# A change to a kernel

A Trainium2 kernel in raw Bass. Each change is traced through the code before it is run; then its result is given, and at the end why.

## The inputs

From the reference program:

~~~python
kernel_name = 'mk_adj_preln_d4_adj_r2_dc1f47'
~~~

The reference program's inputs, by name, type and shape:

~~~text
x: float32 [16, 512, 256]
adj: float32 [16, 512, 512]
L0_gnn_W1: float32 [512, 256]
L0_gnn_b1: float32 [512]
L0_gnn_gamma: float32 [512]
L0_gnn_beta: float32 [512]
L0_gnn_W2: float32 [256, 512]
L0_gnn_b2: float32 [256]
L1_gnn_Wv: float32 [256, 256]
L1_gnn_bv: float32 [256]
L1_gnn_aw: float32 [512, 1]
L1_gnn_ab: float32 [1]
L1_gnn_Wk: float32 [3, 256, 256]
L1_gnn_bk: float32 [3, 256]
L2_gnn_Wp: float32 [8, 256, 32]
L2_gnn_bp: float32 [8, 32]
L2_gnn_C: float32 [8, 32, 32]
L3_gnn_kernel: float32 [256, 256]
~~~

## The kernel

This version passes the check below. Parts that the changes do not touch are left out, as marked.

~~~python
from contextlib import ExitStack
import concourse.bass as bass
from concourse import mybir
F32 = mybir.dt.float32
F32R = mybir.dt.float32r
ALU = mybir.AluOpType
ACT = mybir.ActivationFunctionType
P = 128
EPS = 1e-5
SLOPE = 0.2
class Signal:
    def __init__(self, sem, per, step=1):
        self.sem, self.per, self.step = sem, per, step
    def after(self, g, k, ago=0):
        return g.turn * (self.per * self.step) + (k - (g.delay + ago) * self.per) * self.step
class Chain(Signal):
    def begin(self):
        self.n = 0
    def link(self, instruction):
        self.n += 1
        instruction.then_inc(self.sem, 1)
    def end(self):
        assert self.n == self.per, (self.n, self.per)
class Graph:
    def __init__(self, turn, delay):
        self.turn, self.delay = turn, delay
    def index(self):
        return self.turn - self.delay
    def exists(self, graphs):
        return not isinstance(self.turn, int) or 0 <= self.index() < graphs
def seen(g, ago):
    return not isinstance(g.turn, int) or g.index() >= ago
def run_turn(b, graphs, steps):
    for delay, step, *which in steps:
        g = Graph(b, delay)
        if g.exists(graphs):
            step(g, *which)
def graph_layers(nc, x, adj, adjT, W1T, b1, gamma, beta, W2T, b2, WvT, bv, aw, ab, Wk, bk, Wp, bp, CT, K3, out):
    G, N, D = x.shape
    NT, DT = N // P, D // P
    DH = W1T.shape[1]
    HT_ = DH // P
    HEADS = 2 * 4
    KH = D // HEADS
    UNITS = 2 * NT
    assert NT == 4 and DT == 2 and KH == 32 and DH == 512
    with ExitStack() as ctx:
        def sb(name, shape, dt=F32):
            return ctx.enter_context(nc.sbuf_tensor(name, shape, dt))
        def sem(name):
            return ctx.enter_context(nc.semaphore(name))
# ... lines 52 to 54 left out
        rows = sb("rows", [P, NT, N])
# ... lines 56 to 58 left out
        hf = sb("hf", [P, NT, D])
# ... lines 60 to 65 left out
        xp_n = sb("xp_n", [P, NT, D])
# ... lines 67 to 71 left out
        y_part = att[:, 1, 0:2].rearrange("p t (u d) -> p (t u) d", d=D)
        xh_t = sb("xh_t", [P, 2, N])
        exp_s = lambda i: hf[:, 2 * (i % 2):2 * (i % 2) + 2].rearrange("p t d -> p (t d)")
        w1 = sb("w1", [P, 2, DT, DH], F32R)
        w2 = sb("w2", [P, 2, HT_, D], F32R)
        wk = sb("wk", [P, 2, DT, 2 * D], F32R)
        wq = sb("wq", [P, 2, DT, D], F32R)
        v1 = sb("v1", [P, 2, DT, P], F32R)
        wp = sb("wp", [P, 2, DT, D], F32R)
        k3 = sb("k3", [P, 2, DT, D], F32R)
        ct = sb("ct", [P, DT, P])
        sel = sb("sel", [P, P], F32R)
        rowb = sb("rowb", [P, 2, D], F32R)
        b1_bc = sb("b1_bc", [P, DH])
        b2_bc = sb("b2_bc", [P, D])
        v2_bc = sb("v2_bc", [P, D])
        ident = sb("ident", [P, P])
        prm = sb("prm", [P, 24])
        gam_c, bet_c, bp_c = prm[:, 0:4], prm[:, 4:8], prm[:, 8:10]
        aw_c, bv_c, ab_c, bva = prm[:, 10:14], prm[:, 14:16], prm[:, 16:17], prm[:, 17:19]
        cst, asum = prm[:, 19:20], prm[:, 20:22]
        mhalf = sb("mhalf", [P, 4])
        cnt = sb("cnt", [P, NT])
        be = sb("be", [P, NT])
        dsum = sb("dsum", [P, NT])
        dmax = sb("dmax", [P, NT])
        dn = sb("dn", [P, NT])
        si = sb("si", [P, 2, NT])
        rs = sb("rs", [P, NT])
        bns_f = sb("bns_f", [P, NT, 6])
        mean_f = sb("mean_f", [P, 3, NT])
        tmp_f = sb("tmp_f", [P, 2, NT])
        var_f = sb("var_f", [P, 3, NT])
        rstd_f = sb("rstd_f", [P, 3, NT])
# ... lines 106 to 109 left out
        rstd_b = sb("rstd_b", [P, 2, NT])
        msum = sb("msum", [P, NT])
        mask = sb("mask", [P, NT])
        ring_f = [ctx.enter_context(nc.psum_tensor(f"ring_f{i}", [P, N], F32)) for i in range(3)]
        ring_b = [ctx.enter_context(nc.psum_tensor(f"ring_b{i}", [P, 2, N], F32)) for i in range(2)]
        pv_acc = ctx.enter_context(nc.psum_tensor("pv_acc", [P, N], F32))
        T_M, T_U, T_CONV, T_ZT, T_XW, T_M2, T_Y, T_HT, T_SJ, T_Q, T_TT, T_R, T_X2 = (
            0, 2, 4, 8, 12, 14, 16, 18, 20, 21, 25, 29, 31)
        FRONT_TILES = 33
        H_M, H_U, H_ZT, H_XW, H_M2, H_HT, H_Q, H_TT, H_R = 0, 2, 4, 8, 10, 12, 14, 18, 22
        B_HT, B_XP, B_XC, B_XN, B_S, B_OT, B_TT, B_O = 0, 1, 2, 3, 4, 20, 21, 22
        BACK_TILES = 23
        def back_bank(tile):
            return (tile + (tile >= B_OT)) % 2
        def drained_at(tile):
            return tile + 1 if tile < T_SJ else tile
        def back_drained_at(tile):
            return {B_HT: 1, B_XC: 2, B_OT: 19, B_TT: 20}.get(tile, tile - B_S + 3)
        STACK_LOADS = 3 * 4
        STACK = 3 * KH
# ... lines 130 to 136 left out
        stored = Signal(sem("stored"), 1, 16)
        inc_made = Signal(sem("inc_made"), 2)
        var_made = Signal(sem("var_made"), 3)
        normed = Signal(sem("normed"), 2)
        h_hi_made = Signal(sem("h_hi_made"), 1)
        z_made = Signal(sem("z_made"), NT)
        si_made = Signal(sem("si_made"), 2)
        max_made = Signal(sem("max_made"), NT)
        trans_made = Signal(sem("trans_made"), NT)
        drained = Signal(sem("drained"), FRONT_TILES - 1)
        var_b_made = Signal(sem("var_b_made"), 2)
        normed_b = Signal(sem("normed_b"), 2)
        x_kept = Signal(sem("x_kept"), 1)
        xp_hi_made = Signal(sem("xp_hi_made"), 1)
        mask_made = Signal(sem("mask_made"), 1)
        drained_b = Signal(sem("drained_b"), 20)
        dve_f = Chain(sem("dve_f"), 18)
        dve_b = Chain(sem("dve_b"), 6)
        h_made = Signal(sem("h_made"), 2)
        hi_made = Signal(sem("hi_made"), 24)
        relu_made = Signal(sem("relu_made"), NT)
        exp_made = Signal(sem("exp_made"), NT)
        h_b_made = Signal(sem("h_b_made"), 2)
# ... lines 160 to 169 left out
        full = Signal(sem("full"), FRONT_TILES)
# ... lines 171 to 173 left out
        const_made = sem("const_made")
        set_dve = sem("set_dve")
        set_pe = sem("set_pe")
        set_act = sem("set_act")
        PARAM_LOADS = 20
        SET_FIRST = 25
        SET_DONE = 42
        BE_LINK = 5
        stage, stage2 = att[:].rearrange("p a h n -> p (a h n)"), hb[:].rearrange("p t d -> p (t d)")
        staged = lambda a: a.rearrange("p (t n) -> p t n", t=2)
        weights = ((w1, staged(stage[:, 0:1024])), (wk[:, :, :, 0:D], staged(stage[:, 2048:2560])),
                   (wk[:, :, :, D:2 * D], staged(stage[:, 2560:3072])), (wq, staged(stage[:, 3072:3584])),
                   (wp, staged(stage[:, 3584:4096])), (k3, staged(stage2[:, 0:512])))
        block = ctx.enter_context(nc.Block())
        def all_turns(engine, turn):
            for b in (-1, 0, 1, 2):
                turn(b)
            with engine.Fori(3, G - 1) as b:
                turn(b)
            for b in (G - 1, G, G + 1):
                turn(b)
        @block.sync
        def _(sp):
            nat = lambda a: a.rearrange("(t p) n -> p t n", p=P)
            def load_x(g):
                sp.dma_start(x_in[:], nat(x[g.index()])).then_inc(x_loaded.sem, 16)
            def load_adj(g):
                sp.dma_start(adj_n[:], nat(adj[g.index()])).then_inc(adj_loaded.sem, 16)
            def load_wrow(g):
                sp.dma_start(wrow[:], adj[g.index()][0:1, :].broadcast_to([P, N])).then_inc(wrow_loaded.sem, 16)
            def load_adjt(g):
                sp.dma_start(rows[:], nat(adjT[g.index()])).then_inc(adjt_loaded.sem, 16)
            def load_at(g):
                sp.dma_start(at[:], nat(adjT[g.index()])).then_inc(at_loaded.sem, 16)
# ... lines 208 to 236 left out
            def stack(dst, src, part, group, loaded):
                for h in range(4):
                    sp.dma_start(
                        dst[32 * group:32 * group + 32, h:HEADS:4, :].bitcast(F32),
                        src[32 * h:32 * h + 32, part, :].rearrange("p (t n) -> p t n", t=2).bitcast(F32),
                    ).then_inc(loaded.sem, 16)
# ... lines 243 to 258 left out
            def next_x(g):
                if seen(g, 1):
                    sp.wait_ge(xh_sum.sem, xh_sum.after(g, 1, ago=1))
                    load_x(g)
            def next_wrow(g):
                if seen(g, 1):
                    sp.wait_ge(drained.sem, drained.after(g, drained_at(T_CONV), ago=1))
                    load_wrow(g)
            def next_adj(g):
                if seen(g, 1):
                    sp.wait_ge(trans_made.sem, trans_made.after(g, NT, ago=1))
                    load_adj(g)
            def next_adjt(g):
                if seen(g, 1):
                    sp.wait_ge(full.sem, full.after(g, T_TT + NT, ago=1))
                    load_adjt(g)
            def next_at(g):
                if seen(g, 1):
                    sp.wait_ge(full_b.sem, full_b.after(g, B_TT + 1, ago=1))
                    load_at(g)
            def store(g):
                sp.wait_ge(y_made.sem, y_made.after(g, 1))
                sp.dma_start(nat(out[g.index()]), xb[:]).then_inc(stored.sem, 16)
            def turn(b):
                run_turn(b, G, (
                    (-1, next_x), (-1, next_adjt), (-1, next_wrow), (-1, next_adj), (0, next_at), (1, store),
                    (0, stack_p), (0, stack_c),
                ))
# ... lines 287 to 295 left out
            def rstd(g, k):
                pool.wait_ge(var_made.sem, var_made.after(g, k + 1))
                pool.tensor_tensor(rstd_f[:, k], var_f[:, k], mhalf[:], ALU.pow).then_inc(rstd_made.sem, 1)
            def rstd_back(g, k):
                pool.wait_ge(var_b_made.sem, var_b_made.after(g, k + 1))
                pool.tensor_tensor(rstd_b[:, k], var_b[:, k], mhalf[:], ALU.pow).then_inc(rstd_b_made.sem, 1)
            def f_norm0(g):
                rstd(g, 0)
            def f_h0(g):
                pool.wait_ge(h_hi_made.sem, h_hi_made.after(g, 1))
                pool.tensor_tensor(m1[:, 1], hf[:], m1[:, 0].bitcast(F32), ALU.subtract)\
                    .then_inc(h_lo_made.sem, 1)
# ... lines 308 to 316 left out
            def f_rstd1(g):
                rstd(g, 1)
            def f_rstd2(g):
                rstd(g, 2)
            def k_rstd2(g):
                rstd_back(g, 0)
            def k_rstd3(g):
                rstd_back(g, 1)
            def k_xp(g):
                pool.wait_ge(xp_hi_made.sem, xp_hi_made.after(g, 1))
                pool.tensor_tensor(xp_s[:, 1], att[:, 0, 0:2].rearrange("p t n -> p (t n)"),
                                   xp_s[:, 0].bitcast(F32), ALU.subtract).then_inc(xp_lo_made.sem, 1)
            def k_y(g):
                pool.wait_ge(copied_b.sem, copied_b.after(g, 3))
                pool.tensor_tensor(xb[:], y_part, xb[:], ALU.add).then_inc(y_made.sem, 1)
            def turn(b):
                run_turn(b, G, (
                    (2, k_y), (1, k_xp), (0, f_sum), (0, f_rstd2), (-1, f_norm0), (-1, f_h0), (1, k_rstd3),
                    (0, k_rstd2), (-1, f_rstd1),
                ))
            all_turns(pool, turn)
        @block.scalar
        def _(act):
            def set_up():
                act.wait_ge(par_loaded, 16 * PARAM_LOADS)
                for w, src in weights:
                    act.activation(w[:, 0], src, ACT.Copy).then_inc(set_act, 1)
            def hi(g, tile, dst):
                act.wait_ge(full.sem, full.after(g, tile + 1))
                act.activation(dst, ring_f[tile % 3][:], ACT.Copy).then_inc(hi_made.sem, 1)
            def hi_scaled(g, k, tile, dst_of):
                act.wait_ge(full.sem, full.after(g, tile + 1))
                for i in range(2):
                    t = 2 * k + i
                    ins = act.activation(dst_of(t), ring_f[tile % 3][:, i * D:(i + 1) * D], ACT.Copy,
                                         scale=be[:, t:t + 1])
                ins.then_inc(hi_made.sem, 1)
            def relu_h(g, k):
                act.wait_ge(normed.sem, normed.after(g, k + 1))
                act.activation(hf[:], hf[:], ACT.Relu).then_inc(h_made.sem, 1)
            def f_m(g):
                act.wait_ge(dve_f.sem, dve_f.after(g, BE_LINK))
                for k in range(2):
                    hi_scaled(g, k, T_M + k, lambda t: m2[:, 0, t * D:(t + 1) * D])
            def f_u(g):
                for c in range(2):
                    hi(g, T_U + c, uz[:, 0, c * N:(c + 1) * N])
            def f_conv1(g):
                if not seen(g, 1):
                    set_up()
                for i in range(NT):
                    act.wait_ge(drained.sem, drained.after(g, drained_at(T_CONV + i)))
                    act.activation(rows[:, i], rows[:, i], ACT.Relu).then_inc(relu_made.sem, 1)
            def f_zT(g):
                for k in range(HT_):
                    hi(g, T_ZT + k, uz[:].rearrange("p a n -> p (a n)")[:, k * N:(k + 1) * N])
            def f_xw(g, k):
                hi(g, T_XW + k, m1[:, 0, 2 * k:2 * k + 2].rearrange("p t d -> p (t d)"))
            def f_m2(g):
                for k in range(2):
                    hi_scaled(g, k, T_M2 + k, lambda t: m2[:, 0, t * D:(t + 1) * D])
            def f_hT(g):
                for c in range(2):
                    hi(g, T_HT + c, uz[:, 0, c * N:(c + 1) * N])
            def f_exp(g, i):
                if i == 0:
                    act.wait_ge(si_made.sem, si_made.after(g, 2))
                    act.wait_ge(full.sem, full.after(g, T_SJ + 1))
                act.activation(rows[:, i], ring_f[T_SJ % 3][:], ACT.Exp, bias=si[:, 0, i:i + 1], scale=1.0)
                if i >= 2:
                    act.wait_ge(max_made.sem, max_made.after(g, i - 1))
                act.activation(exp_s(i), ring_f[T_SJ % 3][:], ACT.Exp, bias=si[:, 1, i:i + 1],
                               scale=SLOPE).then_inc(exp_made.sem, 1)
            def f_q(g, i):
                tile = T_Q + i
                act.wait_ge(full.sem, full.after(g, tile + 1))
                act.activation(m1[:, 0, i], ring_f[tile % 3][:, 0:D], ACT.Copy).then_inc(hi_made.sem, 1)
            def f_tt(g):
                for j in range(NT):
                    hi(g, T_TT + j, inc_n[:, j])
            def f_r(g, k):
                hi(g, T_R + k, m2[:, 0, k * 2 * D:(k + 1) * 2 * D])
            pair = lambda tile: ring_b[back_bank(tile)]
            def k_norm2(g):
                act.wait_ge(normed_b.sem, normed_b.after(g, 1))
                act.activation(hb[:], hb[:], ACT.Relu).then_inc(h_b_made.sem, 1)
            def k_hT(g):
                act.wait_ge(full_b.sem, full_b.after(g, B_HT + 1))
                act.activation(xc_s[:, 0], pair(B_HT)[:].rearrange("p t n -> p (t n)"), ACT.Copy)\
                   .then_inc(hi_b_made.sem, 1)
            def k_xp(g):
                act.wait_ge(full_b.sem, full_b.after(g, B_XP + 1))
                for c in range(2):
                    ins = act.activation(att[:, 0, c], pair(B_XP)[:, c], ACT.Identity, bias=bp_c[:, c:c + 1],
                                         scale=1.0)
                ins.then_inc(copied_b.sem, 1)
            def k_xc(g):
                act.wait_ge(full_b.sem, full_b.after(g, B_XC + 1))
                act.activation(xc_s[:, 0], pair(B_XC)[:].rearrange("p t n -> p (t n)"), ACT.Copy)\
                   .then_inc(hi_b_made.sem, 1)
                act.wait_ge(full_b.sem, full_b.after(g, B_XN + 1))
                act.activation(xp_n[:].rearrange("p t d -> p (t d)"), pair(B_XN)[:].rearrange("p t n -> p (t n)"),
                               ACT.Copy).then_inc(copied_b.sem, 1)
            def xh_copy(g, part):
                act.wait_ge(pv_made.sem, pv_made.after(g, 4 * part + 4))
                act.activation(xh_t[:, part], pv_acc[:], ACT.Copy).then_inc(xh_copied.sem, 1)
            def k_unit(g, u):
                for half in range(2):
                    act.wait_ge(drained_b.sem, drained_b.after(g, back_drained_at(B_S + 2 * u + half)))
                    v = att[:, u % 2, 2 * half:2 * half + 2]
                    act.activation(v, v, ACT.Tanh).then_inc(tanh_made.sem, 1)
                if u == 4:
                    xh_copy(g, 0)
            def k_outT(g):
                xh_copy(g, 1)
            def k_norm3(g):
                act.wait_ge(normed_b.sem, normed_b.after(g, 2))
                for i in range(NT):
                    ins = act.activation(hb[:, i], hb[:, i], ACT.Relu, accum_out=msum[:, i:i + 1])
                ins.then_inc(h_b_made.sem, 1)
            def k_ax(g):
                act.wait_ge(full_b.sem, full_b.after(g, B_TT + 1))
                act.activation(stk_c[:, 0:2], pair(B_TT)[:], ACT.Copy).then_inc(hi_b_made.sem, 1)
            def k_out(g):
                act.wait_ge(full_b.sem, full_b.after(g, B_O + 1))
                act.wait_ge(mask_made.sem, mask_made.after(g, 1))
                for i in range(NT):
                    ins = act.activation(y_part[:, i], pair(B_O)[:, i // 2, (i % 2) * D:(i % 2) * D + D], ACT.Relu,
                                         scale=mask[:, i:i + 1])
                ins.then_inc(copied_b.sem, 1)
            def f_h0(g):
                relu_h(g, 0)
            def f_norm1(g):
                relu_h(g, 1)
            def turn(b):
                run_turn(b, G, (
                    (0, f_m), (2, k_ax), (0, f_u), (1, k_norm2), (0, f_conv1), (1, k_hT), (2, k_out), (0, f_zT),
                    (1, k_xp), (0, f_xw, 0), (0, f_xw, 1), (1, k_xc), (0, f_m2), (0, f_norm1), (0, f_hT),
                    (1, k_unit, 0), (0, f_exp, 0), (0, f_q, 0), (1, k_unit, 1), (0, f_exp, 1), (1, k_unit, 2),
                    (0, f_exp, 2), (0, f_exp, 3), (1, k_unit, 3), (1, k_unit, 4), (0, f_q, 1), (0, f_q, 2),
                    (0, f_q, 3), (0, f_tt), (1, k_unit, 5), (1, k_unit, 6), (1, k_unit, 7), (0, f_r, 0), (0, f_r, 1),
                    (-1, f_h0), (1, k_outT), (1, k_norm3),
                ))
            all_turns(act, turn)
        @block.vector
        def _(dve):
            n_set = [0]
            def step(ins, now=False):
                n_set[0] += 1
                ins.then_inc(set_dve, 1)
                if now:
                    dve.wait_ge(set_dve, n_set[0])
            def split(dst_hi, dst_lo, src):
                step(dve.tensor_copy(dst_hi, src), now=True)
                step(dve.tensor_tensor(dst_lo, src, dst_hi.bitcast(F32), ALU.subtract))
            def weight_lo(k):
                w, src = weights[k]
                dve.wait_ge(set_act, k + 1)
                step(dve.tensor_tensor(w[:, 1], src, w[:, 0].bitcast(F32), ALU.subtract))
            def bias_row(k, src, tmp):
                step(dve.tensor_copy(rowb[0:1, k], src[0:1]), now=True)
                step(dve.tensor_copy(tmp[32:33], src[32:33]), now=True)
                step(dve.tensor_tensor(rowb[32:33, k], src[32:33], tmp[32:33].bitcast(F32), ALU.subtract))
            def set_up():
# ... lines 481 to 503 left out
                assert n_set[0] == SET_FIRST, n_set[0]
                dve.wait_ge(set_dve, SET_FIRST)
            def set_up_weights():
                for k in range(1, len(weights)):
                    weight_lo(k)
            def set_up_rest():
                step(dve.tensor_tensor(xh_t[0:64, 0, 0:D], xh_t[0:64, 0, 0:D], xh_t[0:64, 0, D:2 * D], ALU.add), now=True)
                step(dve.tensor_tensor(xh_t[0:64, 0, 0:D], xh_t[0:64, 0, 0:D], xh_t[0:64, 1, 0:D], ALU.add), now=True)
                bias_row(1, xh_t[0:64, 0, 0:D], xc_s[0:64, 0, 0:D])
                for c in range(DT):
                    split(v1[:, 0, c], v1[:, 1, c], ring_b[0][:, 1, c * P:(c + 1) * P])
                step(dve.tensor_copy(v2_bc[:], ring_b[1][:, 0, 0:D]))
                step(dve.tensor_scalar(cst, pv_acc[:, 0:1], ab_c, None, ALU.add), now=True)
                step(dve.tensor_tensor(cst, pv_acc[:, 1:2], cst, ALU.add))
                assert n_set[0] == SET_DONE, n_set[0]
                dve.wait_ge(set_dve, SET_DONE)
            def here(chain, g):
                dve.wait_ge(chain.sem, chain.after(g, chain.n))
            def stats(chain, g, src, width, bns, mean, var, tmp, ready, given=None):
                if given is None:
                    for i in range(NT):
# ... lines 525 to 537 left out
            def lo(g, k, tile, dst, hi_part):
                dve.wait_ge(hi_made.sem, hi_made.after(g, k + 1))
                dve.tensor_tensor(dst, ring_f[tile % 3][:], hi_part.bitcast(F32), ALU.subtract)\
                   .then_inc(drained.sem, 1)
            def lo_scaled(g, k, h, tile, dst_of, hi_of):
                dve.wait_ge(hi_made.sem, hi_made.after(g, h + 1))
                for i in range(2):
                    t = 2 * k + i
                    ins = dve.scalar_tensor_tensor(dst_of(t), ring_f[tile % 3][:, i * D:(i + 1) * D], be[:, t:t + 1],
                                                   hi_of(t).bitcast(F32), ALU.mult, ALU.subtract)
                ins.then_inc(drained.sem, 1)
            def f_H(g):
                dve.wait_ge(adj_loaded.sem, adj_loaded.after(g, 1))
                if seen(g, 1):
                    dve.wait_ge(full.sem, full.after(g, FRONT_TILES, ago=1))
                dve.tensor_scalar(inc_n[:], adj_n[:], 0.0, None, ALU.not_equal).then_inc(inc_made.sem, 1)
# ... lines 554 to 575 left out
            def f_stats0(g):
                dve_f.begin()
                dve.wait_ge(x_loaded.sem, x_loaded.after(g, 1))
                stats(dve_f, g, x_in, D, bns_f, mean_f[:, 0], var_f[:, 0], tmp_f, var_made)
            def f_norm0(g):
                dve.wait_ge(rstd_made.sem, rstd_made.after(g, 1))
                for i in range(NT):
                    ins = dve.tensor_scalar(hf[:, i], x_in[:, i], mean_f[:, 0, i:i + 1], rstd_f[:, 0, i:i + 1],
                                            ALU.subtract, ALU.mult)
                ins.then_inc(normed.sem, 1)
            def f_h0(g):
                dve.wait_ge(h_made.sem, h_made.after(g, 1))
                if seen(g, 1):
                    dve.wait_ge(full.sem, full.after(g, T_R + 2, ago=1))
                dve.tensor_copy(m1[:, 0], hf[:]).then_inc(h_hi_made.sem, 1)
            def f_m(g):
                for k in range(2):
                    lo_scaled(g, k, H_M + k, T_M + k, lambda t: m2[:, 1, t * D:(t + 1) * D],
                              lambda t: m2[:, 0, t * D:(t + 1) * D])
            def f_u(g):
                for c in range(2):
                    lo(g, H_U + c, T_U + c, uz[:, 1, c * N:(c + 1) * N], uz[:, 0, c * N:(c + 1) * N])
            def f_conv1(g):
                def node_stats(i):
                    dve.wait_ge(relu_made.sem, relu_made.after(g, i + 1))
                    return dve.bn_stats(bns_f[:, i], rows[:, i])
# ... lines 602 to 611 left out
            def f_z(g):
                dve.wait_ge(rstd_made.sem, rstd_made.after(g, 2))
                for i in range(NT):
                    dve.tensor_scalar(rows[:, i], rows[:, i], mean_f[:, 1, i:i + 1], rstd_f[:, 1, i:i + 1],
                                      ALU.subtract, ALU.mult).then_inc(z_made.sem, 1)
            def f_zT(g):
                for k in range(HT_):
                    lo(g, H_ZT + k, T_ZT + k, m2[:].rearrange("p a n -> p (a n)")[:, k * N:(k + 1) * N],
                       uz[:].rearrange("p a n -> p (a n)")[:, k * N:(k + 1) * N])
                if not seen(g, 1):
                    set_up_weights()
            def f_xw(g, k):
                v = m1[:, :, 2 * k:2 * k + 2].rearrange("p a t d -> p a (t d)")
                lo(g, H_XW + k, T_XW + k, v[:, 1], v[:, 0])
                if k == 1 and not seen(g, 1):
                    set_up_rest()
            def f_m2(g):
                for k in range(2):
                    lo_scaled(g, k, H_M2 + k, T_M2 + k, lambda t: m2[:, 1, t * D:(t + 1) * D],
                              lambda t: m2[:, 0, t * D:(t + 1) * D])
            def f_y(g):
                dve.wait_ge(xh_sum.sem, xh_sum.after(g, 2))
                for k in range(2):
                    tile = T_Y + k
                    dve.wait_ge(full.sem, full.after(g, tile + 1))
                    for i in range(2):
                        t = 2 * k + i
                        ins = dve.scalar_tensor_tensor(xf[:, t], ring_f[tile % 3][:, i * D:(i + 1) * D],
                                                       dn[:, t:t + 1], xf[:, t], ALU.mult, ALU.add)
                    ins.then_inc(drained.sem, 1)
            def f_stats2(g):
                dve.wait_ge(drained.sem, drained.after(g, drained_at(T_Y + 1)))
                stats(dve_f, g, xf, D, bns_f, mean_f[:, 2], var_f[:, 2], tmp_f, var_made)
            def f_norm1(g):
                dve.wait_ge(rstd_made.sem, rstd_made.after(g, 3))
                for i in range(NT):
                    ins = dve.tensor_scalar(hf[:, i], xf[:, i], mean_f[:, 2, i:i + 1], rstd_f[:, 2, i:i + 1],
                                            ALU.subtract, ALU.mult)
                ins.then_inc(normed.sem, 1)
            def f_hT(g):
                for c in range(2):
                    lo(g, H_HT + c, T_HT + c, uz[:, 1, c * N:(c + 1) * N], uz[:, 0, c * N:(c + 1) * N])
            def f_si(g):
                dve.wait_ge(h_made.sem, h_made.after(g, 2))
                for i in range(NT):
                    ins = dve.scalar_tensor_tensor(rows[:, i, 0:D], hf[:, i], 1.0, v2_bc[:], ALU.mult, ALU.mult,
                                                   accum_out=si[:, 0, i:i + 1])
                dve_f.link(ins)
                here(dve_f, g)
                dve.tensor_scalar(si[:, 0], si[:, 0], cst, None, ALU.add).then_inc(si_made.sem, 1)
                dve.wait_ge(si_made.sem, si_made.after(g, 1))
                dve.tensor_scalar(si[:, 1], si[:, 0], SLOPE, None, ALU.mult).then_inc(si_made.sem, 1)
            def f_q(g, i):
                tile = T_Q + i
                dve.wait_ge(hi_made.sem, hi_made.after(g, H_Q + i + 1))
                dve.tensor_tensor(m1[:, 1, i], ring_f[tile % 3][:, 0:D], m1[:, 0, i].bitcast(F32), ALU.subtract)\
                   .then_inc(drained.sem, 1)
            def masked(g, i):
                dve.wait_ge(max_made.sem, max_made.after(g, i + 1))
                return dve.scalar_tensor_tensor(rows[:, i], adj_n[:, i], 1.0, rows[:, i], ALU.mult, ALU.mult,
                                                accum_out=rs[:, i:i + 1])
            def f_alpha(g, i):
                dve.wait_ge(exp_made.sem, exp_made.after(g, i + 1))
                dve.tensor_tensor(rows[:, i], rows[:, i], exp_s(i), ALU.max).then_inc(max_made.sem, 1)
                if i:
                    masked(g, i - 1)
            def f_sums(g):
                dve_f.link(masked(g, NT - 1))
                here(dve_f, g)
                dve_f.link(dve.tensor_scalar(rs[:], rs[:], 1e-12, None, ALU.add))
                here(dve_f, g)
                dve_f.link(dve.reciprocal(rs[:], rs[:]))
            def f_trans(g):
                here(dve_f, g)
                for i in range(NT):
                    dve.tensor_scalar(rows[:, i], rows[:, i], rs[:, i:i + 1], None, ALU.mult)\
                       .then_inc(trans_made.sem, 1)
                dve_f.end()
            def f_tt(g):
                for j in range(NT):
                    lo(g, H_TT + j, T_TT + j, inc_t[:, j], inc_n[:, j])
            def f_r(g, k):
                v = slice(k * 2 * D, (k + 1) * 2 * D)
                lo(g, H_R + k, T_R + k, m2[:, 1, v], m2[:, 0, v])
            def f_x2(g, k):
                tile = T_X2 + k
                dve.wait_ge(full.sem, full.after(g, tile + 1))
                v = slice(2 * k, 2 * k + 2)
                dve.scalar_tensor_tensor(xf[:, v], ring_f[tile % 3][:].rearrange("p (t d) -> p t d", t=2), 0.0,
                                         xf[:, v], ALU.max, ALU.add).then_inc(drained.sem, 1)
            pair = lambda tile: ring_b[back_bank(tile)]
            def k_stats2(g):
                dve_b.begin()
                dve.wait_ge(drained.sem, drained.after(g, drained_at(T_X2 + 1)))
                stats(dve_b, g, xf, D, bns_b, mean_b[:, 0], var_b[:, 0], tmp_b, var_b_made)
            def norm_back(g, k, src):
                dve.wait_ge(rstd_b_made.sem, rstd_b_made.after(g, k + 1))
                for i in range(NT):
                    ins = dve.tensor_scalar(hb[:, i], src[:, i], mean_b[:, k, i:i + 1], rstd_b[:, k, i:i + 1],
                                            ALU.subtract, ALU.mult)
                ins.then_inc(normed_b.sem, 1)
            def k_norm2(g):
                norm_back(g, 0, xf)
            def k_keep(g):
                if seen(g, 1):
                    dve.wait_ge(stored.sem, stored.after(g, 1, ago=1))
                dve.tensor_copy(xb[:], xf[:]).then_inc(x_kept.sem, 1)
            def k_hT(g):
                dve.wait_ge(hi_b_made.sem, hi_b_made.after(g, 1))
                dve.tensor_tensor(xc_s[:, 1], pair(B_HT)[:].rearrange("p t n -> p (t n)"), xc_s[:, 0].bitcast(F32),
                                  ALU.subtract).then_inc(drained_b.sem, 1)
            def k_xp(g):
                if seen(g, 1):
                    dve.wait_ge(stk_p_loaded.sem, stk_p_loaded.after(g, STACK_LOADS, ago=1))
                dve.wait_ge(copied_b.sem, copied_b.after(g, 1))
                dve.tensor_copy(xp_s[:, 0], att[:, 0, 0:2].rearrange("p t n -> p (t n)")).then_inc(xp_hi_made.sem, 1)
            def k_xc(g):
                dve.wait_ge(hi_b_made.sem, hi_b_made.after(g, 2))
                dve.tensor_tensor(xc_s[:, 1], pair(B_XC)[:].rearrange("p t n -> p (t n)"), xc_s[:, 0].bitcast(F32),
                                  ALU.subtract).then_inc(drained_b.sem, 1)
# ... lines 732 to 755 left out
            def k_stats3(g):
                dve.wait_ge(drained_b.sem, drained_b.after(g, back_drained_at(B_OT)))
                stats(dve_b, g, xb, D, bns_b, mean_b[:, 1], var_b[:, 1], tmp_b, var_b_made)
                dve_b.end()
            def k_norm3(g):
                norm_back(g, 1, xb)
            def k_mask(g):
                dve.wait_ge(h_b_made.sem, h_b_made.after(g, 2))
                dve.tensor_scalar(mask[:], msum[:], 0.0, None, ALU.is_gt).then_inc(mask_made.sem, 1)
            def k_ax(g):
                dve.wait_ge(hi_b_made.sem, hi_b_made.after(g, 3))
                dve.tensor_tensor(stk_c[:, 2:4], pair(B_TT)[:], stk_c[:, 0:2].bitcast(F32), ALU.subtract)\
                   .then_inc(drained_b.sem, 1)
            def turn(b):
                run_turn(b, G, (
                    (1, f_x2, 0), (1, f_x2, 1), (2, k_mask), (0, f_H), (0, f_HT), (1, k_stats2), (0, f_m), (0, f_dn),
                    (0, f_u), (2, k_ax), (1, k_norm2), (0, f_conv1), (1, k_hT), (0, f_z), (0, f_zT), (1, k_xp),
                    (0, f_xw, 0), (1, k_keep), (0, f_xw, 1), (0, f_m2), (1, k_xc), (0, f_y), (0, f_stats2),
                    (0, f_norm1), (1, k_unit, 0), (0, f_si), (0, f_hT), (1, k_unit, 1), (0, f_alpha, 0), (0, f_q, 0),
                    (1, k_unit, 2), (0, f_alpha, 1), (1, k_unit, 3), (0, f_alpha, 2), (1, k_unit, 4),
                    (0, f_alpha, 3), (0, f_sums), (0, f_q, 1), (0, f_trans), (0, f_q, 2), (0, f_q, 3), (0, f_tt),
                    (1, k_unit, 5), (-1, f_stats0), (1, k_unit, 6), (1, k_unit, 7), (-1, f_norm0), (0, f_r, 0),
                    (-1, f_h0), (0, f_r, 1), (1, k_outT), (1, k_stats3), (1, k_norm3),
                ))
            all_turns(dve, turn)
        @block.tensor
        def _(pe):
            def products(dst, pairs, first=True, last=True):
                for n, (lhsT, rhs) in enumerate(pairs):
                    ins = pe.matmul(dst, lhsT, rhs, start=(first and n == 0), stop=(last and n == len(pairs) - 1),
                                    skip_group_check=True)
                return ins
            def three(lh, ll, rh, rl):
                return [(lh, rh), (lh, rl), (ll, rh)]
            def set_up():
                ones = xp_n[:, 0, 0:P]
                wvt = stage2[:, 512:1024].rearrange("p (t n) -> p t n", t=2)
                pe.wait_ge(par_loaded, 16 * PARAM_LOADS)
                pe.wait_ge(set_dve, 11)
                products(ring_b[0][0:64, 0, 0:D], [(xp_n[:, 1, k * 64:k * 64 + 64], stage[:, 1024 + k * D:1024 + (k + 1) * D])
                                                for k in range(HT_)])
                for c in range(DT):
                    products(ring_b[0][:, 1, c * P:(c + 1) * P], [(wvt[:, f, c * P:(c + 1) * P], xp_n[:, 2, f * P:(f + 1) * P])
                                                               for f in range(DT)])
                products(ring_b[1][:, 0, 0:D], [(xp_n[:, 3, f * P:(f + 1) * P], wvt[:, f]) for f in range(DT)])
                products(pv_acc[:, 0:2], [(ones, bva)]).then_inc(set_pe, 1)
                pe.wait_ge(set_dve, SET_FIRST)
            pe.wait_ge(const_made, 3)
            def bank(g, tile):
                before, ago = (tile - 3, 0) if tile >= 3 else (FRONT_TILES - 3 + tile, 1)
                if before == T_SJ:
                    if seen(g, ago):
                        pe.wait_ge(exp_made.sem, exp_made.after(g, NT, ago=ago))
                else:
                    if seen(g, ago):
                        pe.wait_ge(drained.sem, drained.after(g, drained_at(before), ago=ago))
                return ring_f[tile % 3]
            def bank_b(g, tile):
# ... lines 814 to 843 left out
            def conv(g, i, c):
                v = slice(c * N + i * P, c * N + (i + 1) * P)
                ps = bank(g, T_CONV + i) if c == 0 else ring_f[(T_CONV + i) % 3]
                ins = products(ps[:], three(uz[:, 0, v], uz[:, 1, v], w1[:, 0, c], w1[:, 1, c]), c == 0, c == 1)
                if c == 1:
                    ins.then_inc(full.sem, 1)
# ... lines 850 to 861 left out
            def f_zT(g):
                pe.wait_ge(z_made.sem, z_made.after(g, NT))
                for k in range(HT_):
                    ps = bank(g, T_ZT + k)
                    for i in range(NT):
                        ins = pe.transpose(ps[:, i * P:(i + 1) * P], rows[:, i, k * P:(k + 1) * P], ident[:])
                    ins.then_inc(full.sem, 1)
# ... lines 869 to 889 left out
            def f_m2(g):
                for half in range(2):
                    pe.wait_ge(drained.sem, drained.after(g, drained_at(T_XW + half)))
                    for k in range(2):
# ... lines 894 to 899 left out
                        if half == 1:
                            ins.then_inc(full.sem, 1)
            def f_y(g):
                for half in range(2):
                    pe.wait_ge(drained.sem, drained.after(g, drained_at(T_M2 + half)))
                    for k in range(2):
                        ps = bank(g, T_Y + k) if half == 0 else ring_f[(T_Y + k) % 3]
# ... lines 907 to 911 left out
                        if half == 1:
                            ins.then_inc(full.sem, 1)
            def f_hT(g):
                pe.wait_ge(h_made.sem, h_made.after(g, 2))
                for c in range(2):
                    ps = bank(g, T_HT + c)
                    for i in range(NT):
                        ins = pe.transpose(ps[:, i * P:(i + 1) * P], hf[:, i, c * P:(c + 1) * P], ident[:])
                    ins.then_inc(full.sem, 1)
            def h1t(i):
                return [(uz[:, 0, c * N + i * P:c * N + (i + 1) * P], uz[:, 1, c * N + i * P:c * N + (i + 1) * P])
                        for c in range(DT)]
            def f_sj(g):
                if not seen(g, 1):
                    pe.wait_ge(set_dve, SET_DONE)
                ps = bank(g, T_SJ)
                for c in range(DT):
                    pe.wait_ge(drained.sem, drained.after(g, drained_at(T_HT + c)))
                    v = slice(c * N, (c + 1) * N)
                    ins = products(ps[:], three(v1[:, 0, c], v1[:, 1, c], uz[:, 0, v], uz[:, 1, v]), c == 0, c == 1)
                ins.then_inc(full.sem, 1)
            def f_q(g, i):
                ps = bank(g, T_Q + i)
                pairs = []
                for c, (hh, hl) in enumerate(h1t(i)):
                    pairs += three(hh, hl, wq[:, 0, c], wq[:, 1, c])
                products(ps[:, 0:D], pairs).then_inc(full.sem, 1)
            def f_tt(g):
                pe.wait_ge(trans_made.sem, trans_made.after(g, NT))
                for j in range(NT):
                    ps = bank(g, T_TT + j)
                    for i in range(NT):
                        ins = pe.transpose(ps[:, i * P:(i + 1) * P], rows[:, i, j * P:(j + 1) * P], ident[:])
                    ins.then_inc(full.sem, 1)
            def hop(g, tile, prev, w_at, bias, part, split_at):
                for q in range(2):
                    if part == 0:
# ... lines 949 to 954 left out
                if part == 0:
                    pe.wait_ge(drained.sem, drained.after(g, drained_at(split_at)))
                else:
                    pe.wait_ge(drained.sem, drained.after(g, drained_at(tile - 1)))
                for q in range(2):
                    for i in (2 * q, 2 * q + 1):
# ... lines 961 to 968 left out
            def f_r(g, part):
                hop(g, T_R, lambda half, j: m1[:, half, j], D, False, part, T_TT + 1)
            def f_x2(g, part):
                hop(g, T_X2, lambda half, j: m2[:, half, j * D:(j + 1) * D], 0, True, part, T_R)
# ... lines 973 to 1048 left out
                        pairs += three(stk_c[:, c, v], stk_c[:, 2 + c, v], k3[:, 0, c], k3[:, 1, c])
                    ins = products(ps[:, i // 2, (i % 2) * D:(i % 2 + 1) * D], pairs)
                ins.then_inc(full_b.sem, 1)
            def turn(b):
                run_turn(b, G, (
                    (0, f_u), (0, f_conv1), (1, k_hT), (2, k_out), (1, k_xp), (0, f_zT), (0, f_xw, 0), (0, f_xw, 1),
                    (1, k_xc), (0, f_m2), (0, f_y), (1, k_scores, 0), (0, f_hT), (1, k_scores, 1), (0, f_sj),
                    (0, f_q, 0), (1, k_attend, 0), (1, k_scores, 2), (1, k_attend, 1), (1, k_scores, 3),
                    (1, k_attend, 2), (1, k_scores, 4), (0, f_q, 1), (0, f_q, 2), (1, k_attend, 3), (0, f_q, 3),
                    (1, k_scores, 5), (1, k_attend, 4), (0, f_tt), (0, f_r, 0), (1, k_scores, 6), (1, k_attend, 5),
                    (1, k_scores, 7), (0, f_r, 1), (1, k_attend, 6), (1, k_attend, 7), (1, k_outT), (0, f_x2, 0),
                    (0, f_x2, 1), (1, k_ax, 0), (-1, f_m), (1, k_ax, 1),
                ))
            all_turns(pe, turn)
def kernel(**inputs):
# ... lines 1064 to 1068 left out
    C = a["L2_gnn_C"]
# ... lines 1070 to 1086 left out
    for name, v in data.items():
        arrays[f"in_{name}"] = flat(v)
        args.append(nc.dram_tensor(f"in_{name}", v.shape, mybir.dt.from_np(v.dtype), kind="ExternalInput").ap())
    out = nc.dram_tensor("out_x", a["x"].shape, F32, kind="ExternalOutput").ap()
# ... lines 1091 to 1094 left out
~~~

## The check

Each version is built for the chip and then run in the instruction-level simulator with its race detector on. The run must end, and the outputs must be finite and agree with the reference within bounds. A version can fail by a data race, a semaphore race, a deadlock, NaN or inf, wrong values, a read of memory that it has not written, or a refusal by the build. The simulator fills memory that was never written with NaN and refuses most reads of bytes that still belong to an earlier tile.

## Change 1, to the kernel above

~~~diff
--- before.py
+++ after.py
@@ -75,7 +75,7 @@
         w1 = sb("w1", [P, 2, DT, DH], F32R)
         w2 = sb("w2", [P, 2, HT_, D], F32R)
         wk = sb("wk", [P, 2, DT, 2 * D], F32R)
-        wq = sb("wq", [P, 2, DT, D], F32R)
+        wq = sb("wq", [P, 2, DT, D + 2], F32R)
         v1 = sb("v1", [P, 2, DT, P], F32R)
         wp = sb("wp", [P, 2, DT, D], F32R)
         k3 = sb("k3", [P, 2, DT, D], F32R)
@@ -84,8 +84,9 @@
         rowb = sb("rowb", [P, 2, D], F32R)
         b1_bc = sb("b1_bc", [P, DH])
         b2_bc = sb("b2_bc", [P, D])
-        v2_bc = sb("v2_bc", [P, D])
+        v2_c = sb("v2_c", [P, DT, 2])
         ident = sb("ident", [P, P])
+        cst2 = sb("cst2", [P, 2])
         prm = sb("prm", [P, 24])
         gam_c, bet_c, bp_c = prm[:, 0:4], prm[:, 4:8], prm[:, 8:10]
         aw_c, bv_c, ab_c, bva = prm[:, 10:14], prm[:, 14:16], prm[:, 16:17], prm[:, 17:19]
@@ -96,7 +97,7 @@
         dsum = sb("dsum", [P, NT])
         dmax = sb("dmax", [P, NT])
         dn = sb("dn", [P, NT])
-        si = sb("si", [P, 2, NT])
+        si = sb("si", [P, NT, 2])
         rs = sb("rs", [P, NT])
         bns_f = sb("bns_f", [P, NT, 6])
         mean_f = sb("mean_f", [P, 3, NT])
@@ -113,8 +114,8 @@
         ring_f = [ctx.enter_context(nc.psum_tensor(f"ring_f{i}", [P, N], F32)) for i in range(3)]
         ring_b = [ctx.enter_context(nc.psum_tensor(f"ring_b{i}", [P, 2, N], F32)) for i in range(2)]
         pv_acc = ctx.enter_context(nc.psum_tensor("pv_acc", [P, N], F32))
-        T_M, T_U, T_CONV, T_ZT, T_XW, T_M2, T_Y, T_HT, T_SJ, T_Q, T_TT, T_R, T_X2 = (
-            0, 2, 4, 8, 12, 14, 16, 18, 20, 21, 25, 29, 31)
+        T_M, T_U, T_CONV, T_ZT, T_XW, T_M2, T_Y, T_HT, T_Q, T_SJ, T_TT, T_R, T_X2 = (
+            0, 2, 4, 8, 12, 14, 16, 18, 20, 24, 25, 29, 31)
         FRONT_TILES = 33
         H_M, H_U, H_ZT, H_XW, H_M2, H_HT, H_Q, H_TT, H_R = 0, 2, 4, 8, 10, 12, 14, 18, 22
         B_HT, B_XP, B_XC, B_XN, B_S, B_OT, B_TT, B_O = 0, 1, 2, 3, 4, 20, 21, 22
@@ -140,7 +141,7 @@
         normed = Signal(sem("normed"), 2)
         h_hi_made = Signal(sem("h_hi_made"), 1)
         z_made = Signal(sem("z_made"), NT)
-        si_made = Signal(sem("si_made"), 2)
+        si_made = Signal(sem("si_made"), NT)
         max_made = Signal(sem("max_made"), NT)
         trans_made = Signal(sem("trans_made"), NT)
         drained = Signal(sem("drained"), FRONT_TILES - 1)
@@ -150,7 +151,7 @@
         xp_hi_made = Signal(sem("xp_hi_made"), 1)
         mask_made = Signal(sem("mask_made"), 1)
         drained_b = Signal(sem("drained_b"), 20)
-        dve_f = Chain(sem("dve_f"), 18)
+        dve_f = Chain(sem("dve_f"), 17)
         dve_b = Chain(sem("dve_b"), 6)
         h_made = Signal(sem("h_made"), 2)
         hi_made = Signal(sem("hi_made"), 24)
@@ -177,12 +178,12 @@
         set_act = sem("set_act")
         PARAM_LOADS = 20
         SET_FIRST = 25
-        SET_DONE = 42
+        SET_DONE = 48
         BE_LINK = 5
         stage, stage2 = att[:].rearrange("p a h n -> p (a h n)"), hb[:].rearrange("p t d -> p (t d)")
         staged = lambda a: a.rearrange("p (t n) -> p t n", t=2)
         weights = ((w1, staged(stage[:, 0:1024])), (wk[:, :, :, 0:D], staged(stage[:, 2048:2560])),
-                   (wk[:, :, :, D:2 * D], staged(stage[:, 2560:3072])), (wq, staged(stage[:, 3072:3584])),
+                   (wk[:, :, :, D:2 * D], staged(stage[:, 2560:3072])), (wq[:, :, :, 0:D], staged(stage[:, 3072:3584])),
                    (wp, staged(stage[:, 3584:4096])), (k3, staged(stage2[:, 0:512])))
         block = ctx.enter_context(nc.Block())
         def all_turns(engine, turn):
@@ -380,12 +381,12 @@
                     hi(g, T_HT + c, uz[:, 0, c * N:(c + 1) * N])
             def f_exp(g, i):
                 if i == 0:
-                    act.wait_ge(si_made.sem, si_made.after(g, 2))
+                    act.wait_ge(si_made.sem, si_made.after(g, NT))
                     act.wait_ge(full.sem, full.after(g, T_SJ + 1))
-                act.activation(rows[:, i], ring_f[T_SJ % 3][:], ACT.Exp, bias=si[:, 0, i:i + 1], scale=1.0)
+                act.activation(rows[:, i], ring_f[T_SJ % 3][:], ACT.Exp, bias=si[:, i, 0:1], scale=1.0)
                 if i >= 2:
                     act.wait_ge(max_made.sem, max_made.after(g, i - 1))
-                act.activation(exp_s(i), ring_f[T_SJ % 3][:], ACT.Exp, bias=si[:, 1, i:i + 1],
+                act.activation(exp_s(i), ring_f[T_SJ % 3][:], ACT.Exp, bias=si[:, i, 1:2],
                                scale=SLOPE).then_inc(exp_made.sem, 1)
             def f_q(g, i):
                 tile = T_Q + i
@@ -452,9 +453,9 @@
                 run_turn(b, G, (
                     (0, f_m), (2, k_ax), (0, f_u), (1, k_norm2), (0, f_conv1), (1, k_hT), (2, k_out), (0, f_zT),
                     (1, k_xp), (0, f_xw, 0), (0, f_xw, 1), (1, k_xc), (0, f_m2), (0, f_norm1), (0, f_hT),
-                    (1, k_unit, 0), (0, f_exp, 0), (0, f_q, 0), (1, k_unit, 1), (0, f_exp, 1), (1, k_unit, 2),
-                    (0, f_exp, 2), (0, f_exp, 3), (1, k_unit, 3), (1, k_unit, 4), (0, f_q, 1), (0, f_q, 2),
-                    (0, f_q, 3), (0, f_tt), (1, k_unit, 5), (1, k_unit, 6), (1, k_unit, 7), (0, f_r, 0), (0, f_r, 1),
+                    (1, k_unit, 0), (0, f_q, 0), (0, f_q, 1), (1, k_unit, 1), (0, f_q, 2), (0, f_q, 3), (0, f_exp, 0),
+                    (1, k_unit, 2), (0, f_exp, 1), (0, f_exp, 2), (1, k_unit, 3), (0, f_exp, 3), (1, k_unit, 4),
+                    (0, f_tt), (1, k_unit, 5), (1, k_unit, 6), (1, k_unit, 7), (0, f_r, 0), (0, f_r, 1),
                     (-1, f_h0), (1, k_outT), (1, k_norm3),
                 ))
             all_turns(act, turn)
@@ -512,9 +513,14 @@
                 bias_row(1, xh_t[0:64, 0, 0:D], xc_s[0:64, 0, 0:D])
                 for c in range(DT):
                     split(v1[:, 0, c], v1[:, 1, c], ring_b[0][:, 1, c * P:(c + 1) * P])
-                step(dve.tensor_copy(v2_bc[:], ring_b[1][:, 0, 0:D]))
+                for c in range(DT):
+                    step(dve.tensor_copy(v2_c[:, c, 0:1], ring_b[1][:, 0, 2 * c:2 * c + 1]))
+                    step(dve.tensor_scalar(v2_c[:, c, 1:2], ring_b[1][:, 0, 2 * c:2 * c + 1], SLOPE, None, ALU.mult),
+                         now=True)
+                split(wq[:, 0, :, D:D + 2], wq[:, 1, :, D:D + 2], v2_c[:])
                 step(dve.tensor_scalar(cst, pv_acc[:, 0:1], ab_c, None, ALU.add), now=True)
-                step(dve.tensor_tensor(cst, pv_acc[:, 1:2], cst, ALU.add))
+                step(dve.tensor_tensor(cst2[:, 0:1], pv_acc[:, 1:2], cst, ALU.add), now=True)
+                step(dve.tensor_scalar(cst2[:, 1:2], cst2[:, 0:1], SLOPE, None, ALU.mult))
                 assert n_set[0] == SET_DONE, n_set[0]
                 dve.wait_ge(set_dve, SET_DONE)
             def here(chain, g):
@@ -651,19 +657,10 @@
             def f_hT(g):
                 for c in range(2):
                     lo(g, H_HT + c, T_HT + c, uz[:, 1, c * N:(c + 1) * N], uz[:, 0, c * N:(c + 1) * N])
-            def f_si(g):
-                dve.wait_ge(h_made.sem, h_made.after(g, 2))
-                for i in range(NT):
-                    ins = dve.scalar_tensor_tensor(rows[:, i, 0:D], hf[:, i], 1.0, v2_bc[:], ALU.mult, ALU.mult,
-                                                   accum_out=si[:, 0, i:i + 1])
-                dve_f.link(ins)
-                here(dve_f, g)
-                dve.tensor_scalar(si[:, 0], si[:, 0], cst, None, ALU.add).then_inc(si_made.sem, 1)
-                dve.wait_ge(si_made.sem, si_made.after(g, 1))
-                dve.tensor_scalar(si[:, 1], si[:, 0], SLOPE, None, ALU.mult).then_inc(si_made.sem, 1)
             def f_q(g, i):
                 tile = T_Q + i
                 dve.wait_ge(hi_made.sem, hi_made.after(g, H_Q + i + 1))
+                dve.tensor_tensor(si[:, i], ring_f[tile % 3][:, D:D + 2], cst2[:], ALU.add).then_inc(si_made.sem, 1)
                 dve.tensor_tensor(m1[:, 1, i], ring_f[tile % 3][:, 0:D], m1[:, 0, i].bitcast(F32), ALU.subtract)\
                    .then_inc(drained.sem, 1)
             def masked(g, i):
@@ -771,9 +768,9 @@
                     (1, f_x2, 0), (1, f_x2, 1), (2, k_mask), (0, f_H), (0, f_HT), (1, k_stats2), (0, f_m), (0, f_dn),
                     (0, f_u), (2, k_ax), (1, k_norm2), (0, f_conv1), (1, k_hT), (0, f_z), (0, f_zT), (1, k_xp),
                     (0, f_xw, 0), (1, k_keep), (0, f_xw, 1), (0, f_m2), (1, k_xc), (0, f_y), (0, f_stats2),
-                    (0, f_norm1), (1, k_unit, 0), (0, f_si), (0, f_hT), (1, k_unit, 1), (0, f_alpha, 0), (0, f_q, 0),
-                    (1, k_unit, 2), (0, f_alpha, 1), (1, k_unit, 3), (0, f_alpha, 2), (1, k_unit, 4),
-                    (0, f_alpha, 3), (0, f_sums), (0, f_q, 1), (0, f_trans), (0, f_q, 2), (0, f_q, 3), (0, f_tt),
+                    (0, f_norm1), (1, k_unit, 0), (0, f_hT), (1, k_unit, 1), (0, f_q, 0), (0, f_q, 1),
+                    (1, k_unit, 2), (0, f_q, 2), (0, f_q, 3), (0, f_alpha, 0), (1, k_unit, 3), (0, f_alpha, 1),
+                    (0, f_alpha, 2), (1, k_unit, 4), (0, f_alpha, 3), (0, f_sums), (0, f_trans), (0, f_tt),
                     (1, k_unit, 5), (-1, f_stats0), (1, k_unit, 6), (1, k_unit, 7), (-1, f_norm0), (0, f_r, 0),
                     (-1, f_h0), (0, f_r, 1), (1, k_outT), (1, k_stats3), (1, k_norm3),
                 ))
@@ -797,7 +794,9 @@
                 for c in range(DT):
                     products(ring_b[0][:, 1, c * P:(c + 1) * P], [(wvt[:, f, c * P:(c + 1) * P], xp_n[:, 2, f * P:(f + 1) * P])
                                                                for f in range(DT)])
-                products(ring_b[1][:, 0, 0:D], [(xp_n[:, 3, f * P:(f + 1) * P], wvt[:, f]) for f in range(DT)])
+                for c in range(DT):
+                    products(ring_b[1][:, 0, 2 * c:2 * c + 2], [(wvt[:, f, c * P:(c + 1) * P], xp_n[:, 3, f * P:f * P + 2])
+                                                                for f in range(DT)])
                 products(pv_acc[:, 0:2], [(ones, bva)]).then_inc(set_pe, 1)
                 pe.wait_ge(set_dve, SET_FIRST)
             pe.wait_ge(const_made, 3)
@@ -922,20 +921,21 @@
                 return [(uz[:, 0, c * N + i * P:c * N + (i + 1) * P], uz[:, 1, c * N + i * P:c * N + (i + 1) * P])
                         for c in range(DT)]
             def f_sj(g):
-                if not seen(g, 1):
-                    pe.wait_ge(set_dve, SET_DONE)
                 ps = bank(g, T_SJ)
                 for c in range(DT):
-                    pe.wait_ge(drained.sem, drained.after(g, drained_at(T_HT + c)))
                     v = slice(c * N, (c + 1) * N)
                     ins = products(ps[:], three(v1[:, 0, c], v1[:, 1, c], uz[:, 0, v], uz[:, 1, v]), c == 0, c == 1)
                 ins.then_inc(full.sem, 1)
             def f_q(g, i):
+                if i == 0 and not seen(g, 1):
+                    pe.wait_ge(set_dve, SET_DONE)
                 ps = bank(g, T_Q + i)
+                if i == 0:
+                    pe.wait_ge(drained.sem, drained.after(g, drained_at(T_HT + 1)))
                 pairs = []
                 for c, (hh, hl) in enumerate(h1t(i)):
                     pairs += three(hh, hl, wq[:, 0, c], wq[:, 1, c])
-                products(ps[:, 0:D], pairs).then_inc(full.sem, 1)
+                products(ps[:, 0:D + 2], pairs).then_inc(full.sem, 1)
             def f_tt(g):
                 pe.wait_ge(trans_made.sem, trans_made.after(g, NT))
                 for j in range(NT):
@@ -1052,9 +1052,9 @@
             def turn(b):
                 run_turn(b, G, (
                     (0, f_u), (0, f_conv1), (1, k_hT), (2, k_out), (1, k_xp), (0, f_zT), (0, f_xw, 0), (0, f_xw, 1),
-                    (1, k_xc), (0, f_m2), (0, f_y), (1, k_scores, 0), (0, f_hT), (1, k_scores, 1), (0, f_sj),
-                    (0, f_q, 0), (1, k_attend, 0), (1, k_scores, 2), (1, k_attend, 1), (1, k_scores, 3),
-                    (1, k_attend, 2), (1, k_scores, 4), (0, f_q, 1), (0, f_q, 2), (1, k_attend, 3), (0, f_q, 3),
+                    (1, k_xc), (0, f_m2), (0, f_y), (1, k_scores, 0), (0, f_hT), (1, k_scores, 1), (0, f_q, 0),
+                    (0, f_q, 1), (1, k_attend, 0), (1, k_scores, 2), (0, f_q, 2), (0, f_q, 3), (0, f_sj),
+                    (1, k_attend, 1), (1, k_scores, 3), (1, k_attend, 2), (1, k_scores, 4), (1, k_attend, 3),
                     (1, k_scores, 5), (1, k_attend, 4), (0, f_tt), (0, f_r, 0), (1, k_scores, 6), (1, k_attend, 5),
                     (1, k_scores, 7), (0, f_r, 1), (1, k_attend, 6), (1, k_attend, 7), (1, k_outT), (0, f_x2, 0),
                     (0, f_x2, 1), (1, k_ax, 0), (-1, f_m), (1, k_ax, 1),
~~~

### Trace

1. The diff, hunk by hunk.
- `wq` widens to `D + 2` columns per part and chunk.
- `v2_bc` goes; `v2_c` `[P, DT, 2]` and `cst2` `[P, 2]` come.
- `si` becomes `[P, NT, 2]`.
- T_Q moves to 20..23, T_SJ to 24.
- `si_made` per graph 2→4; `dve_f` 18→17; SET_DONE 42→48; the `weights` entry for wq is sliced to `0:D`.
- ACT `f_exp` waits for NT and takes its bias from `si[:, i, 0:1]` and `si[:, i, 1:2]`; ACT order: q0..q3 before the exps.
- DVE set-up: `v2_c`, its split into wq's tail, `cst2`.
- DVE `f_si` goes; `f_q` adds an op that writes `si[:, i]`; DVE order changes.
- PE set-up: `ring_b[1][:, 0, 2c:2c+2]` in place of a 256-column product.
- PE `f_sj` loses the SET_DONE wait and the T_HT waits; `f_q` gains both and writes 258 columns; PE order changes.

2. Set-up counts. The old tail was 1 (`v2_bc`) plus 2 (`cst`). The new one is 4 (`v2_c`) + 2 (split) + 3 (`cst`, `cst2` twice) = 9. 42 + 6 = 48, so the assert holds. `dve_f` loses exactly the one `dve_f.link(ins)` of `f_si`: 17. BE_LINK 5 belongs to a link before that point; the middle of the chain is in left-out lines (`stats`, `f_dn`), but none of them changed.

3. Does the set-up product give the same vector? The old result at [m, d] was the sum over f, k of `xp_n[k, 3, fP+m] * wvt[k, f, d]`, used as a broadcast over m, so column m of that block is the same for every m in use. The new one has `wvt[:, f, cP:(c+1)P]` stationary and two of those columns moving: partition m holds element cP+m, in two equal columns. `v2_c[:, c, 0]` takes column 2c (0, then 2), and entry 1 is SLOPE times it. The second group's start clears written-bits of the bank, but group c=0 is finished and its data stay, as the Trainium skill's PSUM page states for `first_mm`. `set_pe` follows on the last product; the DVE wait for it is in the left-out part of `set_up`, which already had to cover ring_b[1] and pv_acc.

4. Same-engine hazards in the new tail. `v2_c[:, c, 1:2]` is stepped with `now=True`, which waits for all earlier steps, so `split` reads finished bytes. The hi copy also waits before the lo subtract reads it. `cst` waits, `cst2[:, 0:1]` waits, then `cst2[:, 1:2]` reads it, and `dve.wait_ge(set_dve, SET_DONE)` closes. Shapes: `wq[:, 0, :, D:D+2]` is [P, 2, 2], equal to `v2_c[:]`. Each op has at most one PSUM input. The ACT and `weight_lo` writes to wq stop at column D, and their shape [P, 2, 256] matches the staged source.

5. Does PE read wq before it is made? `f_q(g, 0)` for index 0 waits for 48, and v1 used by `f_sj` comes later in PE order. DVE reaches 48 in `f_xw` k=1, which depends on nothing of `f_q`. The first back tiles on ring_b are in turn 1, after turn 0's wait. Closed.

6. Tile numbers. Banks: q0..q3 = 2, 0, 1, 2; sj 24 = 0; TT 25..28 = 1, 2, 0, 1. `drained_at`: 20..23 give 21..24; 25 gives 25; 32 gives 32. DVE drains are hT (19, 20), q (21..24), TT (25..28): agreed. Waits: q0 on tile 17 (18), q3 on tile 20 (21), sj on tile 21 (22), TT0 on 22 (23), TT1 on 23 (24), TT2 (27) has before = 24 = T_SJ and waits for exp_made NT, TT3 on 25 (25). Banks 30..32 for the next graph are as before. hi_made order on ACT is hT, q0..q3, TT: 12..13, 14..17, 18..21, matching H_Q and H_TT.

7. The removed T_HT waits: `f_q` 0 waits for `drained_at(19)` = 20, which covers both lo parts; their hi parts are implied, since DVE waited for hi_made first. sj follows on PE. Closed.

8. The new DVE read of `ring_f[tile % 3][:, D:D + 2]`. ACT's copy of that bank is finished by the hi_made wait, so no ACT/DVE clash. PE reuses the bank only on `drained`, put on the later op of the strict FIFO. Columns 256 and 257 are written by the product to `0:D + 2`, 258 fp32 in a 512 bank. Values: h·v2 + cst and SLOPE times that, equal to the old pair; the three-term split keeps fp32-like precision, as for q.

9. `si` hazards. ACT waits for `si_made.after(g, 4)` before exp 0; all increments are DVE's, in order. The next graph's write of `si` follows `f_alpha(3)`, which waited for exp_made 4, so the last bias read is done.

10. Does losing `f_si` free `rows` or `hf` too early? `f_exp` waits for full(T_SJ+1); PE did both `f_zT` and `f_hT` transposes earlier, so rows and hf have been read. DVE's z writes precede through z_made. exp_s(2), in hf slot 0, waits max_made 1; exp_s(3) waits 2. m1 writes by q wait for full(T_Q+1), after `f_m2`'s reads on PE.

11. Deadlock walk, middle turn. PE q0, q1 need DVE hT; ACT does hT, unit0, q0, q1. DVE: unit0, hT, unit1, q0, q1. PE attend0 needs tanh of unit0, present; scores2 needs unit1 drained, which DVE does before q0. Then PE q2, q3, sj need q0 and q1 drained. ACT q2, q3 after unit1; DVE unit2 needs scores2/attend0, which PE issues before q2. ACT exp0 needs DVE q3 and sj: available. ACT unit2 needs DVE unit2, earlier. DVE alpha0 needs exp0; unit3 needs scores3 and attend1, which PE issues after sj without needing alpha. ACT exp2 needs alpha0; unit3 follows; DVE alpha1, alpha2 need exp1, exp2, both ahead of ACT unit3; exp3 needs alpha1. DVE unit4 needs scores4 and attend2, and scores4 needs unit3 drained. ACT unit4's xh_copy needs attend3, which needs tanh of unit3. PE attend4 then proceeds, and tt needs trans_made after alpha3. No cycle appears. The exact waits of `k_unit`, `k_attend`, `k_scores` and `bank_b` are left out; this uses their visible semaphores' natural meaning. Turns 0 and G drop steps of one side, and turn 0 also runs the set-up, whose SET_DONE wait is taken in step 5.

12. Weighing. No fault stands. The riskiest new access is DVE's `si` read of the PSUM tail with `cst2`, closed by the hi_made wait and the SET_DONE wait. Remaining doubt is in the left-out unit waits under the new order. The forecast is a pass.

Verdict before the run: it passes the check (chance of passing: 87 in 100).

### Result

The version passed the check. It also gave the right result on a Trainium2 chip.

## Why change 1 passed

A near version failed with a data race:

~~~text
PsumBankConflict: PSUM bank conflict (core 0): Activation READ(ring_f2) and the earlier DVE READ(ring_f2) both use PSUM bank 2, partitions 0-31, and nothing orders them: the earlier instruction is DVE instruction #135 and engine Activation is only synchronized with DVE instructions through #134.
Prior Instruction I-1514 : DVE TensorTensor wait:S[full]>=21 out=[dt.float32@si_set:[[8, 128], [1, 2]]] in=[dt.float32@ring_f2_set+256:[[512, 128], [1, 2]], dt.float32@cst2_set:[[2, 128], [1, 2]]] op=AluOpType.add  update:S[si_made]++1
[cut]
~~~

From that version to this one:

~~~diff
--- before.py
+++ after.py
@@ -660,7 +660,6 @@
             def f_q(g, i):
                 tile = T_Q + i
-                dve.wait_ge(full.sem, full.after(g, tile + 1))
+                dve.wait_ge(hi_made.sem, hi_made.after(g, H_Q + i + 1))
                 dve.tensor_tensor(si[:, i], ring_f[tile % 3][:, D:D + 2], cst2[:], ALU.add).then_inc(si_made.sem, 1)
-                dve.wait_ge(hi_made.sem, hi_made.after(g, H_Q + i + 1))
                 dve.tensor_tensor(m1[:, 1, i], ring_f[tile % 3][:, 0:D], m1[:, 0, i].bitcast(F32), ALU.subtract)\
                    .then_inc(drained.sem, 1)
~~~

The easiest place to break is the added DVE read of the wide tile in `f_q`. Tile 20 (q0) lies in `ring_f[20 % 3]`, that is `ring_f2`. ACT copies columns `0:D` of that tile into `m1[:, 0, i]`, and DVE reads columns `D:D + 2` of the same bank for `si[:, i]`. Disjoint columns do not help: the Trainium skill's PSUM page says two engines on one bank and quadrant collide, reads against reads included.

Here `dve.wait_ge(hi_made.sem, hi_made.after(g, H_Q + i + 1))` stands before both DVE reads. ACT increments `hi_made` on its copy, so that copy has finished before DVE touches the bank. `drained` rides on the later DVE op, and PE refills the bank only after it.

The near version waited only for `full` before the `si` add. Its message shows this DVE TensorTensor with `S[full]>=21`, reading `ring_f2_set+256` and `cst2_set`, unordered with an Activation read of `ring_f2`. The Activation instruction is not printed in full; it is likely the `f_q` copy, which waits for the same `full` value. The whole difference is that the `hi_made` wait moved up and took the place of the wait on `full`.

The new operands are ready as well: `SET_DONE` is 48 (42 - 3 + 9), and PE waits for it before the first `f_q`, so `cst2` and the tail of `wq` are written.

The trace in hindsight. The forecast was right. Step 8 decided it: it saw that ACT's copy of the bank is finished by the `hi_made` wait, and step 12 named this as the riskiest access. The near version's run confirms that this is the wait that matters. The recounts hold: 17 links, 48 set-up steps, banks 2, 0, 1, 2 for q and 0 for `T_SJ`, and `hi_made` places 14 to 17 for q. Step 3 rested on the left-out filling of `xp_n` and the left-out wait for `set_pe`, and step 11 on left-out waits of `k_unit`, `k_attend`, `k_scores` and `bank_b`. The simulator run settles those doubts for the simulator: no deadlock and right values. The separate chip run gave the right result there.

To carry over. When a change adds a second engine's read of a PSUM tile that another engine already reads in the same bank and quadrant, check that the two reads are ordered against each other, as here by a wait on that engine's completion before the added read, and not merely each behind the matmul, even where the columns are disjoint.
